# Transformer block: Fourier-domain running-sum attention, then tree-routed feed-forward layer

A Trainium2 kernel in raw Bass, and a series of changes to it. Each change is traced through the code, then its result is given.

The kernel walks 8192 tokens in 32 blocks of 256; `steps` runs `first`, then `step` for block 0, a `Fori` loop, and the last two blocks. For each block the tensor engine projects to Q, K and V in the Fourier domain, the magnitudes are normalised, K and V are bound by complex products, a running sum with `carry` accumulates them, and Q unbinds the sum before an inverse transform. One frequency is handled apart in the small `sp_` tiles, whose matmuls share `bank_i[1]`. A feed-forward part with eight trees follows, two of which fetch their leaf rows by indirect DMA. The scalar, vector, pool, tensor and sync engines each have their own instruction stream, work on fixed SBUF and PSUM buffers, and are ordered by named semaphores whose awaited counts grow with the block index.

## The inputs

The reference program's inputs, by name, type and shape:

~~~text
L0_attn_x: float32 [2, 4096, 512]
L0_attn_Wq: float32 [512, 512]
L0_attn_bq: float32 [512]
L0_attn_Wk: float32 [512, 512]
L0_attn_bk: float32 [512]
L0_attn_Wv: float32 [512, 512]
L0_attn_bv: float32 [512]
L0_ffn_W_in: float32 [2040, 512]
L0_ffn_b_in: float32 [2040]
L0_ffn_W_out: float32 [512, 2040]
~~~

## The kernel

This version passes the check below. Parts that the changes do not touch are left out, as marked.

~~~python
from contextlib import ExitStack
import concourse.bass as bass
from concourse import mybir
P = 128
D = 512
KT = D // P
SEQ = 4096
TOK = 8192
T = 256
J = T // P
NB = TOK // T
SEQ_BLOCKS = SEQ // T
TREES = 8
NODES = 255
INNER = 127
GATHERED = (0, 1)
LEAVES = len(GATHERED)
ROUNDS = ((0, 1),)
ROUND_OF = {g: rnd for rnd, part in enumerate(ROUNDS) for g in part}
COLUMN = {}
for _t in range(TREES):
    for _c in range(1 if _t in GATHERED else 2):
        COLUMN[_t, _c] = len(COLUMN)
DENSE = len(COLUMN)
WIDTH = DENSE * P
ROW, ROW_BIAS, ROW_OUT = 1028, 512, 516
HB = D // 2
QI = D // 4 - 1
INSIDE = [*range(1, QI + 1, 2), *range(2, QI + 1, 2)]
ODDS = (QI + 1) // 2
MIRRORED = ([m for m in INSIDE] + [HB - m for m in INSIDE] + [D - m for m in INSIDE] + [HB + m for m in INSIDE]
            + [0, D // 4, HB, 3 * D // 4])
HALVES = ([D // 4, *range(1, QI + 1)], [0, *(HB - m for m in range(1, QI + 1))],
          [3 * D // 4, *(D - m for m in range(1, QI + 1))], [HB, *(HB + m for m in range(1, QI + 1))])
FOLD_ROWS = [e for part in HALVES for e in part]
EVEN_COLS = HB + 1
COS_EVEN, COS_ODD = slice(0, QI + 2), slice(QI + 2, 2 * QI + 3)
SIN_ODD, SIN_EVEN = slice(2 * QI + 3, 3 * QI + 4), slice(3 * QI + 4, D)
ALU = mybir.AluOpType
ACT = mybir.ActivationFunctionType
# ... lines 41 to 45 left out
AX_X = mybir.AxisListType.X
RMAX = bass.bass_isa.ReduceOp.max
X_SCALE = 2.0 ** 11
LN_EPS = 1e-5
UNIT_EPS = 1e-8
ROOT_DOWN = 2.0 ** -28
ONE_EXP = 1 << 23
LEAST_EXP = 89
TOP = 14
A_DOWN = 2.0 ** -10
OFF_PATH = 2.0 ** 71
HELD = 3
TABLE_SCALE = 2.0 ** 14
IDFT_SCALE = 2.0 / D / TABLE_SCALE
Q, K, V, G_IN, G_OUT = range(5)
GROUPS = 5
PIECES = 4
FOLD_RING = 5
ARENA = 26128
def build(nc, x, wq, wk, wv, b_qkv, w_in_t, b_in_t, w_out_t, dft, eye, table_hi, table_lo, running_d,
          path_d, flags, keep_d, leaf_rows, leaf_ids, out):
    with ExitStack() as ctx:
        def sb(name, shape, dt=F32):
            return ctx.enter_context(nc.sbuf_tensor(name, shape, dt))
        def sem(name):
            return ctx.enter_context(nc.semaphore(name))
# ... lines 72 to 82 left out
        running = sb("running", [P, 2 * P + 3])
        upper, full, row_of = running[:, 0:P], running[:, P:2 * P], running[0:96, 2 * P:2 * P + 3]
        path = sb("path", [P, 2 * P], F16)
        flag = sb("flag", [P, 2])
# ... lines 87 to 100 left out
        one = sb("one", [P, 1])
        leaf_id = sb("leaf_id", [P, LEAVES], F16)
        on_leaf = sb("on_leaf", [P, LEAVES, T], F16)
        leaf_row = sb("leaf_row", [P, LEAVES, J], U32)
        leaf_dot = sb("leaf_dot", [P, LEAVES, J])
        leaf_act = sb("leaf_act", [P, LEAVES, J])
        mx = sb("mx", [P, GROUPS, 16])
        top = sb("top", [1, GROUPS])
# ... lines 109 to 114 left out
        def take(words):
            spot[0] += words
            return arena[:, spot[0] - words:spot[0]]
        raw = take(3 * 4 * T).rearrange("p (x c t) -> p x c t", x=3, c=4)
        sq = take(4 * T).rearrange("p (c t) -> p c t", c=4)
        mag = take(3 * 2 * T).rearrange("p (x c t) -> p x c t", x=3, c=2)
        prod = take(8 * T).rearrange("p (m c t) -> p m c t", m=4, c=2)
        cum = take(4 * T).rearrange("p (c t) -> p c t", c=4)
        z_hi = take(2 * T).bitcast(F16).rearrange("p (c t) -> p c t", c=4)
# ... lines 124 to 129 left out
        xn1 = take(J * D).rearrange("p (j d) -> p j d", j=J)
        xt = take(4 * T).bitcast(F16).rearrange("p (j h k t) -> p j h k t", j=J, h=2, k=KT)
        ffn_spot = spot[0]
        x2t = take(4 * T).bitcast(F16).rearrange("p (j h k t) -> p j h k t", j=J, h=2, k=KT)
        a_hi = take(DENSE * T // 2).bitcast(F16).rearrange("p (m t) -> p m t", m=DENSE)
        a_lo = take(DENSE * T // 2).bitcast(F16).rearrange("p (m t) -> p m t", m=DENSE)
        acts = take(HELD * 2 * T).rearrange("p (r t) -> p r t", r=HELD)
        fetched = take(LEAVES * J * ROW).rearrange("p (g j w) -> p g j w", g=LEAVES, j=J)
        y = fetched[:, 0, :, 0:D]
        xn_pair = sb("xn_pair", [P, J, 2, D], F16)
        odd = sb("odd", [P, J, 2 * QI + 2])
        dec = sb("dec", [P, HELD, T], BF16)
        sp_raw = sb("sp_raw", [96, T])
        sp_den = sb("sp_den", [P, J, 3])
        sp_hat = sb("sp_hat", [P, J, 3])
        sp_kv = sb("sp_kv", [P, J])
        sp_z = sb("sp_z", [P, J])
        sp_carry = sb("sp_carry", [P, 1])
        carry = sb("carry", [P, 4])
        nb1 = sb("nb1", [P, J])
        st1 = sb("st1", [P, J, 6])
        mv1 = sb("mv1", [P, J, 2])
        rs1 = sb("rs1", [P, J])
        st2 = sb("st2", [P, J, 6])
        mv2 = sb("mv2", [P, J, 2])
        rs2 = sb("rs2", [P, J])
        ffn_mem = arena[:, ffn_spot:ffn_spot + DENSE * D]
        wout_s = ffn_mem
        wnat_s = win_mem[:, 0:6144].rearrange("p (x k d) -> p x k d", x=3, k=KT)
        late = ffn_spot + DENSE * D
        dft_s = arena[:, late:late + 1024].rearrange("p (k f) -> p k f", k=2)
# ... lines 161 to 168 left out
        bank_p = [ctx.enter_context(nc.psum_tensor(f"bank_p{n}", [P, D], F32)) for n in range(2)]
        bank_l = [ctx.enter_context(nc.psum_tensor(f"bank_l{n}", [P, D], F32)) for n in range(4)]
        bank_i = [ctx.enter_context(nc.psum_tensor(f"bank_i{n}", [P, D], F32)) for n in range(J)]
        sp_rows = bank_i[1][:, 0:3 * J].rearrange("p (j q) -> p j q", q=3)
        sp_sums = bank_i[1][:, 8:8 + J + 1]
        sp_size = bank_i[1][:, 16:16 + 3 * J].rearrange("p (j q) -> p j q", q=3)
        fold_bank = [*bank_l[0:3], *bank_i]
# ... lines 176 to 217 left out
        raw_im = sem("raw_im")
        sq_ready = sem("sq_ready")
        ss_ready = sem("ss_ready")
        root_ready = sem("root_ready")
        den_ready = sem("den_ready")
        rinv_ready = sem("rinv_ready")
        kv_den_ready = sem("kv_den_ready")
        kv_rinv_ready = sem("kv_rinv_ready")
        k_hat_ready = sem("k_hat_ready")
        q_hat_ready = sem("q_hat_ready")
        sp_rows_full = sem("sp_rows_full")
        sp_abs_ready = sem("sp_abs_ready")
        sp_den_ready = sem("sp_den_ready")
        sp_inv_ready = sem("sp_inv_ready")
        sp_hat_ready = sem("sp_hat_ready")
        sp_kv_ready = sem("sp_kv_ready")
        sp_sums_full = sem("sp_sums_full")
        bound = sem("bound")
        cum_ready = sem("cum_ready")
        carry_ready = sem("carry_ready")
        z_prod = sem("z_prod")
        z_sum = sem("z_sum")
        sp_z_ready = sem("sp_z_ready")
        sp_carry_ready = sem("sp_carry_ready")
        z_hi_ready = sem("z_hi_ready")
        z_lo_ready = sem("z_lo_ready")
        idft_full = sem("idft_full")
        odd_ready = sem("odd_ready")
        folded = sem("folded")
        x1_unfolded = sem("x1_unfolded")
        x1_ready = sem("x1_ready")
# ... lines 249 to 262 left out
        leaf_row_ready = sem("leaf_row_ready")
        leaf_fetched = [sem(f"leaf_fetched{g}") for g in range(LEAVES)]
        leaf_dot_ready = sem("leaf_dot_ready")
        leaf_act_ready = sem("leaf_act_ready")
# ... lines 267 to 274 left out
        def steps(eng, first, step):
            first()
            step(0, True, True)
            with eng.Fori(1, NB - 2) as i:
                step(i, True, True)
            step(NB - 2, True, False)
            step(NB - 1, False, False)
        def chunks(flat):
            w = flat.shape[1] // PIECES
            return [flat[:, c * w:(c + 1) * w] for c in range(PIECES)]
        N_CONST = 6
# ... lines 286 to 289 left out
            def transpose(j, dst, done):
                sp.dma_start_transpose(out=dst[:, j].rearrange("p h k t -> p (h k) t"),
                                       in_=xn_pair[:, j].rearrange("p h d -> p (h d)")).then_inc(done, 16)
# ... lines 293 to 300 left out
            def first():
                sp.dma_start(win_s.rearrange("p (k w) -> p k w", k=KT),
                             w_in_t.rearrange("(k p) w -> p k w", p=P)).then_inc(win_in, 16)
                sp.dma_start(ident[:, :], eye).then_inc(win_in, 16)
                sp.wait_ge(x_loaded, 16)
                sp.dma_start(xr, xa).then_inc(xr_ready, 16)
                for j in range(J):
                    sp.wait_ge(xn1_lo_ready, j + 1)
                    transpose(j, xt, xt_ready)
                sp.wait_ge(ln1_done, J)
                sp.wait_ge(xr_ready, 16)
                sp.dma_start(xa, x_v[1]).then_inc(x_loaded, 16)
                sp.dma_start(wout_s.rearrange("p (m d) -> p m d", d=D), w_out_v).then_inc(wout_in, 16)
                sp.dma_start(keep[:, :], keep_d).then_inc(const_in, 16)
                sp.dma_start(tab_hi[:, :], table_hi).then_inc(const_in, 16)
                sp.dma_start(tab_lo[:, :], table_lo).then_inc(const_in, 16)
                sp.dma_start(running[:, :], running_d).then_inc(const_in, 16)
                sp.dma_start(path[:, :], path_d).then_inc(const_in, 16)
                sp.dma_start(leaf_id[:, :], leaf_ids).then_inc(const_in, 16)
                for j in range(J):
                    sp.wait_ge(proj_full, 6)
                    sp.wait_ge(xn1_lo_ready, J + j + 1)
                    transpose(j, xt, xt_ready)
            def held(value):
                return value if isinstance(value, int) else sp.snap(sp.to_reg(value))
# ... lines 326 to 363 left out
        def _(pe):
# ... lines 365 to 376 left out
            def bound_of(q):
# ... lines 378 to 380 left out
                pe.matmul(bank_l[3][:, 0:KT + 1], ones[:, :], mx[:, q, 0:KT + 1], start=True,
                          stop=True).then_inc(bound_full, 1)
            def fold_tile(q, m):
                g = q * KT + m
# ... lines 385 to 387 left out
                if m == 0:
                    pe.wait_ge(even_ready, q + 1)
                pe.matmul(bank[:, 0:EVEN_COLS], w_even[:, q, 0, d], dft_s[:, 0, 0:EVEN_COLS], start=True, stop=False)
                if m == 0:
                    pe.wait_ge(odd_rows_ready[q], 1)
                pe.matmul(bank[:, P:2 * P], w_odd[0:1, q, 1, d], ones[0:1, :], start=False, stop=False)
                pe.matmul(bank[:, 0:EVEN_COLS], w_even[:, q, 1, d], dft_s[:, 1, 0:EVEN_COLS], start=False, stop=True)
                pe.matmul(bank[:, EVEN_COLS:], w_odd[:, q, 0, d], dft_s[:, 0, EVEN_COLS:], start=True, stop=False)
                pe.matmul(bank[:, EVEN_COLS:], w_odd[:, q, 1, d], dft_s[:, 1, EVEN_COLS:], start=False,
                          stop=True).then_inc(fold_full, 1)
            def peaks_in_row(g):
                pe.wait_ge(peak_ready, 2 * (g - G_IN) + 1)
                pe.matmul(bank_l[3][0:1, 0:P], mxp[:, g:g + 1], ident[:, :], start=True, stop=True).then_inc(bound_full, 1)
            def peak_to_all(g):
                pe.wait_ge(peak_ready, 2 * (g - G_IN) + 2)
                pe.matmul(bank_l[3][:, 0:1], ones[0:1, :], top[0:1, g:g + 1], start=True, stop=True).then_inc(bound_full, 1)
            def products(bank, pairs, done):
                for n, (a, b) in enumerate(pairs):
# ... lines 406 to 450 left out
            def counts(i, t):
                pe.wait_ge(dec_ready, TREES * i + t + 1)
                for c in range(2):
                    mm = pe.matmul(bank_l[t % 4][:, c * T:(c + 1) * T], path[:, c * P:(c + 1) * P],
                                   dec[:, t % HELD, :], start=False, stop=(c == 1), skip_group_check=True)
                mm.then_inc(count_full, 1)
            def nyquist_rows(n):
                pe.wait_ge(raw_im, 3 * n + 3)
                if not isinstance(n, int) or n:
                    pe.wait_ge(x1_ready, J * n)
                for j in range(J):
                    mm = pe.matmul(sp_rows[:, j, :], sp_raw[:, j * P:(j + 1) * P], row_of, start=True, stop=True)
                mm.then_inc(sp_rows_full, 1)
            def nyquist_sums(n):
                pe.wait_ge(sp_kv_ready, n + 1)
                pe.matmul(sp_sums[:, 0:1], upper, sp_kv[:, 0:1], start=True, stop=True)
                pe.matmul(sp_sums[:, 1:2], upper, sp_kv[:, 1:2], start=True, stop=False)
                pe.matmul(sp_sums[:, 1:2], full, sp_kv[:, 0:1], start=False, stop=True)
                pe.matmul(sp_sums[:, 2:3], full, sp_kv[:, 0:1], start=True, stop=False)
                pe.matmul(sp_sums[:, 2:3], full, sp_kv[:, 1:2], start=False, stop=True).then_inc(sp_sums_full, 1)
            def leaf_rows_of(i, rnd):
                if rnd:
                    pe.wait_ge(leaf_row_ready, len(ROUNDS) * i + rnd)
                for g in ROUNDS[rnd]:
                    pe.wait_ge(leaf_ready, LEAVES * i + g + 1)
                    for j in range(J):
                        mm = pe.matmul(bank_i[0][:, J * g + j:J * g + j + 1], on_leaf[:, g, j * P:(j + 1) * P],
                                       leaf_id[:, g:g + 1], start=True, stop=True)
                mm.then_inc(leaf_row_full, 1)
            def down(i, j):
                tok = slice(j * P, (j + 1) * P)
                if isinstance(i, int) and i == 0:
                    pe.wait_ge(wout_hi_done, PIECES)
                    pe.wait_ge(wout_lo_done, PIECES)
                pe.wait_ge(act_ready, TREES * i + 5 + j)
# ... lines 486 to 512 left out
            def first():
                pe.wait_ge(cleared, 1)
                bias_fold()
                fold_tile(Q, 0)
                bound_of(Q)
                fold_tile(Q, 1)
                fold_tile(Q, 2)
                bound_of(K)
                fold_tile(Q, 3)
                bound_of(V)
                for m in range(KT):
                    fold_tile(K, m)
                pe.wait_ge(xt_ready, 16 * J)
                project(0, Q)
                pe.wait_ge(win_in, 16 * 3)
                peaks_in_row(G_IN)
                fold_tile(V, 0)
                peak_to_all(G_IN)
                for m in range(1, KT):
                    fold_tile(V, m)
                project(0, K)
                project(0, V)
                pe.wait_ge(const_in, 16 * N_CONST)
                nyquist_rows(0)
                peaks_in_row(G_OUT)
                nyquist_sums(0)
                peak_to_all(G_OUT)
                pe.wait_ge(z_hi_ready, 2)
                pe.wait_ge(z_lo_ready, 2)
                pe.wait_ge(sp_carry_ready, 1)
                for j in range(J):
                    inverse_transform(j)
# ... lines 545 to 582 left out
        def _(act):
            def std(n, mv, rs, have, done):
                act.wait_ge(have, J * (n + 1))
                act.activation(rs[:, :], mv[:, :, 1], ACT.Sqrt, bias=ln_eps[:, 0:1],
                               scale=X_SCALE ** -2).then_inc(done, 1)
# ... lines 588 to 593 left out
            def nyquist_size(n):
                act.wait_ge(sp_rows_full, n + 1)
                act.activation(sp_size, sp_rows, ACT.Abs).then_inc(sp_abs_ready, 1)
            def z_high(n):
                act.wait_ge(z_sum, n + 1)
                act.activation(z_hi[:, 0:2, :], prod[:, 0], ACT.Copy).then_inc(z_hi_ready, 1)
                act.activation(z_hi[:, 2:4, :], prod[:, 2], ACT.Copy).then_inc(z_hi_ready, 1)
            def high(n, xn, normalised, done):
                for j in range(J):
                    act.wait_ge(normalised, J * n + j + 1)
                    act.activation(xn_pair[:, j, 0, :], xn[:, j, :], ACT.Copy).then_inc(done, 1)
# ... lines 605 to 626 left out
            def root(n, q):
                act.wait_ge(ss_ready, 3 * n + q + 1)
                act.activation(mag[:, q], mag[:, q], ACT.Sqrt).then_inc(root_ready, 1)
# ... lines 630 to 635 left out
            def leaf_row_copy(i, rnd):
# ... lines 637 to 641 left out
                act.activation(leaf_row[:, g:g + n, :].rearrange("p g j -> p (g j)"),
                               bank_i[0][:, J * g:J * (g + n)], ACT.Copy).then_inc(leaf_row_ready, 1)
            def leaf_silu(i, g):
                act.wait_ge(leaf_dot_ready, LEAVES * i + g + 1)
                if not isinstance(i, int) or i:
                    act.wait_ge(leaf_added, LEAVES * (i - 1) + g + 1)
                for j in range(J):
                    ins = act.activation(leaf_act[:, g, j:j + 1], leaf_dot[:, g, j:j + 1], ACT.Silu,
                                         bias=fetched[:, g, j, ROW_BIAS:ROW_BIAS + 1], scale=1.0 / X_SCALE)
                ins.then_inc(leaf_act_ready, 1)
            def silu(i, t):
# ... lines 653 to 660 left out
                ins.then_inc(act_ready, 1)
            def act_high(i, t):
                act.wait_ge(act_ready, TREES * i + t + 1)
                if t == 0 and (not isinstance(i, int) or i):
                    act.wait_ge(out_full, J * i)
                m, wide = COLUMN[t, 0], 1 if t in GATHERED else 2
                act.activation(a_hi[:, m:m + wide, :],
                               acts[:, t % HELD, 0:wide * T].rearrange("p (c t) -> p c t", c=wide), ACT.Copy,
                               scale=s_act[:, 0:1]).then_inc(a_hi_ready, 1)
            def weight_high(src, dst, g, done):
                act.wait_ge(scaled, g + 1)
                act.activation(dst, src, ACT.Copy, scale=sc[:, g:g + 1]).then_inc(done, 1)
            def fold_high(g):
                q, m = g // KT, g % KT
                act.wait_ge(fold_full, g + 1)
                weight_high(fold_bank[g % FOLD_RING][:, :], wf_hi[:, q, m, :], q, wf_hi_done)
# ... lines 677 to 687 left out
            def abs_rows(src, width, column, pieces):
                if pieces:
                    act.wait_ge(rows_summed, pieces)
                act.activation(abs_s[:, 0:width], src, ACT.Abs, accum_out=column).then_inc(rows_summed, 1)
            def projection_rows(q):
                act.wait_ge(proj_in[q], 16)
                abs_rows(wnat_s[:, q].rearrange("p k d -> p (k d)"), KT * D, mx[:, q, 0:1], q)
            def win_rows(c):
                act.wait_ge(win_in, 16 * 3)
                abs_rows(chunks(win_s)[c], WIDTH, mx[:, G_IN, c:c + 1], 3 + c)
            def wout_rows(c):
                act.wait_ge(wout_in, 16)
                abs_rows(chunks(wout_s)[c], WIDTH, mx[:, G_OUT, c:c + 1], 3 + PIECES + c)
            def first():
                act.wait_ge(cleared, 2)
                act.activation(root_warm[:, :], ln_eps[:, :], ACT.Sqrt)
                projection_rows(Q)
                projection_rows(K)
                std(0, mv1, rs1, ln1_mv, ln1_std)
                fold_high(0)
                projection_rows(V)
                high(0, xn1, ln1_done, xn1_hi_ready)
                for m in range(1, KT):
                    fold_high(m)
                for c in range(PIECES):
                    win_rows(c)
                    fold_high(KT + c)
                act.wait_ge(consts_done, 1)
                evac_re(0, Q)
                evac_im(0, Q)
                square(0, Q)
                fold_high(2 * KT)
                root(0, Q)
                fold_high(2 * KT + 1)
                win_high(0)
                fold_high(2 * KT + 2)
                win_high(1)
                fold_high(2 * KT + 3)
                std(1, mv1, rs1, ln1_mv, ln1_std)
                evac_re(0, K)
                evac_im(0, K)
                square(0, K)
                win_high(2)
                root(0, K)
                win_high(3)
                evac_re(0, V)
                evac_im(0, V)
                square(0, V)
                nyquist_size(0)
                act.wait_ge(xt_ready, 16 * J)
                root(0, V)
                for c in range(PIECES):
                    wout_rows(c)
                high(1, xn1, ln1_done, xn1_hi_ready)
                act.wait_ge(z_sum, 1)
                act.activation(z_hi[:, 0:2, :], prod[:, 0], ACT.Copy).then_inc(z_hi_ready, 1)
                act.activation(z_hi[:, 2:4, :], prod[:, 2], ACT.Copy).then_inc(z_hi_ready, 1)
                wout_high(0)
                wout_high(1)
            def step(i, attn, nxt):
# ... lines 748 to 785 left out
                leaf(i, 1)
                act_high(i, 0)
                silu(i, 1)
                if attn:
                    nyquist_size(n)
                silu(i, 2)
                act_high(i, 1)
                act_high(i, 2)
                silu(i, 3)
                leaf_row_copy(i, 0)
                act_high(i, 3)
                silu(i, 4)
                act_high(i, 4)
                if nxt:
                    shifted(n + 1)
                silu(i, 5)
                act_high(i, 5)
                silu(i, 6)
                act_high(i, 6)
                silu(i, 7)
                if nxt:
                    act.wait_ge(x2t_ready, 16 * J * (i + 1))
                    high(n + 1, xn1, ln1_done, xn1_hi_ready)
                act_high(i, 7)
                if attn:
                    z_high(n)
                leaf_silu(i, 0)
                leaf_silu(i, 1)
            steps(act, first, step)
        @block.gpsimd
        def _(pool):
            pool.memset(ones[:, :], 1.0).then_inc(cleared, 1)
            pool.memset(one[:, :], 1.0)
            pool.memset(ln_eps[:, :], LN_EPS * X_SCALE ** -2).then_inc(cleared, 1)
            pool.memset(sp_raw[:, :], 1.0)
            pool.memset(carry[:, :], 0.0)
            pool.memset(sp_carry[:, :], 0.0).then_inc(cleared, 1)
            def sum_squares(n, q):
                pool.wait_ge(sq_ready, 3 * n + q + 1)
                pool.tensor_tensor(mag[:, q].rearrange("p c t -> p (c t)"), sq[:, 0:2].rearrange("p c t -> p (c t)"), sq[:, 2:4].rearrange("p c t -> p (c t)"), ALU.add).then_inc(ss_ready, 1)
            def add_eps(n, q):
                pool.wait_ge(consts_done, 1)
                pool.wait_ge(root_ready, 3 * n + q + 1)
                pool.tensor_scalar(mag[:, q], mag[:, q], eps_s[:, q:q + 1], 1.0 / ROOT_DOWN, ALU.add,
                                   ALU.mult).then_inc(den_ready, 1)
            def q_unit(n):
                pool.wait_ge(rinv_ready, 2 * n + 2)
                pool.tensor_tensor(raw[:, Q, 0:2], raw[:, Q, 0:2], mag[:, Q], ALU.mult)
                pool.tensor_tensor(raw[:, Q, 2:4], raw[:, Q, 2:4], mag[:, Q], ALU.mult).then_inc(q_hat_ready, 1)
            def bind(n):
                pool.wait_ge(k_hat_ready, n + 1)
                kr, ki, vr, vi = raw[:, K, 0:2], raw[:, K, 2:4], raw[:, V, 0:2], raw[:, V, 2:4]
                if not isinstance(n, int) or n:
                    pool.wait_ge(z_hi_ready, 2 * n)
                    pool.wait_ge(z_lo_ready, 2 * n)
                pool.tensor_tensor(prod[:, 0], kr, vr, ALU.mult)
                pool.tensor_tensor(prod[:, 1], ki, vi, ALU.mult)
                pool.tensor_tensor(prod[:, 2], kr, vi, ALU.mult)
                pool.tensor_tensor(prod[:, 3], ki, vr, ALU.mult).then_inc(bound, 1)
            def unbind(n):
                pool.wait_ge(cum_ready, n + 1)
                pool.wait_ge(q_hat_ready, n + 1)
                qr, qi, sr, si = raw[:, Q, 0:2], raw[:, Q, 2:4], cum[:, 0:2], cum[:, 2:4]
                pool.tensor_tensor(prod[:, 0], sr, qr, ALU.mult)
                pool.tensor_tensor(prod[:, 1], si, qi, ALU.mult)
                pool.tensor_tensor(prod[:, 2], si, qr, ALU.mult)
                pool.tensor_tensor(prod[:, 3], sr, qi, ALU.mult).then_inc(z_prod, 1)
            def z_sums(n):
                pool.wait_ge(z_prod, n + 1)
                pool.tensor_tensor(prod[:, 0], prod[:, 0], prod[:, 1], ALU.add)
                pool.tensor_tensor(prod[:, 2], prod[:, 2], prod[:, 3], ALU.subtract).then_inc(z_sum, 1)
            def z_low(n, h):
                pool.wait_ge(z_sum, n + 1)
                pool.wait_ge(z_hi_ready, 2 * n + h + 1)
                part = slice(2 * h, 2 * h + 2)
                pool.tensor_tensor(z_lo[:, part], prod[:, 2 * h], z_hi[:, part], ALU.subtract).then_inc(z_lo_ready, 1)
            def first():
                for q in (K, V):
                    pool.wait_ge(proj_in[q], 16)
                    pool.tensor_tensor(w_odd[:, q], wnat_s[:, q, 0:2], wnat_s[:, q, 2:4],
                                       ALU.subtract).then_inc(odd_rows_ready[q], 1)
                sum_squares(0, Q)
                add_eps(0, Q)
                q_unit(0)
                sum_squares(0, K)
                add_eps(0, K)
                sum_squares(0, V)
            def held(value):
                return value if isinstance(value, int) else pool.snap(pool.to_reg(value))
            def fetch(i, g):
                known, added, stored = held(len(ROUNDS) * i + ROUND_OF[g] + 1), held(LEAVES * i), held(16 * J * i)
                pool.wait_ge(consts_done, 1)
                pool.wait_ge(leaf_row_ready, known)
                if not isinstance(i, int) or i:
                    pool.wait_ge(leaf_added, added)
                    if g == 0:
                        pool.wait_ge(y_stored, stored)
                for j in range(J):
                    pool.indirect_dma_start(fetched[:, g, j, :], None, leaf_rows,
                                            bass.IndirectOffsetOnAxis(leaf_row[:, g, j:j + 1], 0)).then_inc(
                                                leaf_fetched[g], 16)
            def step(i, attn, nxt):
                n = i + 1
                if attn:
                    sum_squares(n, Q)
                    add_eps(n, Q)
                    sum_squares(n, K)
                    sum_squares(n, V)
                    add_eps(n, K)
                    q_unit(n)
                    bind(n)
# ... lines 897 to 905 left out
        def _(dve):
# ... lines 907 to 922 left out
            def next_stats(n):
                dve.wait_ge(x_loaded, 16 * (n + 1))
                stats(n, xa, st1, mv1, ln1_stat, ln1_mv)
# ... lines 926 to 931 left out
            def low_of(n, j, xn, have, done):
                dve.wait_ge(have, J * n + j + 1)
                dve.tensor_tensor(xn_pair[:, j, 1, :], xn[:, j, :], xn_pair[:, j, 0, :],
                                  ALU.subtract).then_inc(done, 1)
            def low(n, xn, have, done):
                for j in range(J):
                    low_of(n, j, xn, have, done)
            def q_inverse(n, h):
                dve.wait_ge(den_ready, 2 * n + Q + 1)
                dve.reciprocal(mag[:, Q, h], mag[:, Q, h]).then_inc(rinv_ready, 1)
            def kv_denominator(n):
                dve.wait_ge(den_ready, 2 * n + K + 1)
                dve.wait_ge(root_ready, 3 * n + V + 1)
                dve.scalar_tensor_tensor(out=mag[:, V], in0=mag[:, V], scalar=eps_s[:, V:V + 1], in1=mag[:, K],
                                         op0=ALU.add, op1=ALU.mult).then_inc(kv_den_ready, 1)
            def kv_inverse(n, h):
                dve.wait_ge(kv_den_ready, n + 1)
                dve.reciprocal(mag[:, V, h], mag[:, V, h]).then_inc(kv_rinv_ready, 1)
            def k_scale(n):
                dve.wait_ge(kv_rinv_ready, 2 * n + 2)
                for part in (slice(0, 2), slice(2, 4)):
                    ins = dve.scalar_tensor_tensor(out=raw[:, K, part], in0=raw[:, K, part], scalar=ROOT_DOWN,
                                                   in1=mag[:, V], op0=ALU.mult, op1=ALU.mult)
                ins.then_inc(k_hat_ready, 1)
            def nyquist_den(n):
                dve.wait_ge(sp_abs_ready, n + 1)
                dve.tensor_tensor(sp_den[:, :, :], sp_size, eps_sp[:, :, :], ALU.add).then_inc(sp_den_ready, 1)
            def nyquist_inverse(n):
                dve.wait_ge(sp_den_ready, n + 1)
                dve.reciprocal(sp_den[:, :, :], sp_den[:, :, :]).then_inc(sp_inv_ready, 1)
            def nyquist_unit(n):
                dve.wait_ge(sp_inv_ready, n + 1)
                dve.tensor_tensor(sp_hat[:, :, :], sp_rows, sp_den[:, :, :], ALU.mult).then_inc(sp_hat_ready, 1)
            def nyquist_bind(n):
                dve.wait_ge(sp_hat_ready, n + 1)
                dve.tensor_tensor(sp_kv[:, :], sp_hat[:, :, K], sp_hat[:, :, V], ALU.mult).then_inc(sp_kv_ready, 1)
            def nyquist_unbind(n):
                dve.wait_ge(sp_sums_full, n + 1)
                dve.scalar_tensor_tensor(out=sp_z[:, :], in0=sp_sums[:, 0:J], scalar=sp_carry[:, 0:1],
                                         in1=sp_hat[:, :, Q], op0=ALU.add, op1=ALU.mult).then_inc(sp_z_ready, 1)
            def nyquist_carry(n):
                dve.wait_ge(sp_z_ready, n + 1)
                dve.tensor_scalar(sp_carry[:, :], sp_sums[:, J:J + 1], sp_carry[:, 0:1], keep[:, bass.ds(n + 1, 1)],
                                  ALU.add, ALU.mult).then_inc(sp_carry_ready, 1)
            def running_sum(n):
                dve.wait_ge(bound, n + 1)
                if not isinstance(n, int) or n:
                    dve.wait_ge(carry_ready, n)
                for c in range(2):
                    dve.tensor_tensor_scan(cum[:, c, :], prod[:, 0, c], prod[:, 1, c], carry[:, c:c + 1],
                                           ALU.add, ALU.subtract)
                for c in range(2):
                    ins = dve.tensor_tensor_scan(cum[:, 2 + c, :], prod[:, 2, c], prod[:, 3, c],
                                                 carry[:, 2 + c:3 + c], ALU.add, ALU.add)
                ins.then_inc(cum_ready, 1)
            def carries(n):
                dve.wait_ge(cum_ready, n + 1)
                dve.tensor_scalar(carry[:, :], cum[:, :, T - 1], keep[:, bass.ds(n + 1, 1)], None,
                                  ALU.mult).then_inc(carry_ready, 1)
# ... lines 991 to 1006 left out
            def leaf_dots(i, g):
                dve.wait_ge(leaf_fetched[g], 16 * J * (i + 1))
                if not isinstance(i, int) or i:
                    dve.wait_ge(leaf_act_ready, LEAVES * (i - 1) + g + 1)
                for j in range(J):
                    row = fetched[:, g, j, 0:D]
# ... lines 1013 to 1015 left out
            def leaf_add(i, g):
                dve.wait_ge(leaf_act_ready, LEAVES * i + g + 1)
                if g:
                    dve.wait_ge(leaf_added, LEAVES * i + g)
                for j in range(J):
                    ins = dve.scalar_tensor_tensor(out=x1[:, j, :], in0=fetched[:, g, j, ROW_OUT:ROW_OUT + D],
                                                   scalar=leaf_act[:, g, j:j + 1], in1=x1[:, j, :], op0=ALU.mult,
                                                   op1=ALU.add)
                ins.then_inc(leaf_added, 1)
            def residual(i, j):
# ... lines 1026 to 1032 left out
                top, odds, evens = sp_z[:, j:j + 1], slice(0, ODDS), slice(ODDS, QI)
                for part, sign in ((odds, ALU.subtract), (evens, ALU.add)):
                    up, down = cos[:, part], cos[:, QI + part.start:QI + part.stop]
                    dve.scalar_tensor_tensor(out=up, in0=ce[:, part], scalar=top, in1=co[:, part], op0=sign, op1=ALU.add)
                    dve.scalar_tensor_tensor(out=down, in0=ce[:, part], scalar=top, in1=co[:, part], op0=sign,
                                             op1=ALU.subtract)
                dve.tensor_tensor(sin[:, 0:QI], so[:, 1:], se, ALU.add)
                dve.tensor_tensor(sin[:, QI:], so[:, 1:], se, ALU.subtract).then_inc(folded, 1)
                between = odd[:, j, QI:QI + 2]
                dve.scalar_tensor_tensor(out=xj[:, edge:edge + 2], in0=ce[:, QI:], scalar=top, in1=between, op0=ALU.add,
                                         op1=ALU.add)
                dve.scalar_tensor_tensor(out=xj[:, edge + 2:edge + 4], in0=ce[:, QI:], scalar=top, in1=between,
                                         op0=ALU.add, op1=ALU.subtract)
                dve.wait_ge(folded, J * i + j + 1)
                dve.tensor_tensor(xj[:, 0:2 * QI], cos, sin, ALU.add)
                dve.tensor_tensor(xj[:, 2 * QI:edge], cos, sin, ALU.subtract).then_inc(x1_unfolded, 1)
                dve.wait_ge(x1_unfolded, J * i + j + 1)
                dve.scalar_tensor_tensor(out=xj, in0=xj, scalar=IDFT_SCALE, in1=xr[:, j, :], op0=ALU.mult,
                                         op1=ALU.add).then_inc(x1_ready, 1)
            def result(i, j):
                dve.wait_ge(out_full, J * i + j + 1)
                dve.wait_ge(leaf_added, LEAVES * (i + 1))
                dve.scalar_tensor_tensor(out=y[:, j, :], in0=bank_l[j][:, :], scalar=s_out[:, 0:1], in1=x1[:, j, :],
                                         op0=ALU.mult, op1=ALU.add).then_inc(y_ready, 1)
            def even_rows(q):
                dve.wait_ge(proj_in[q], 16)
                dve.tensor_tensor(w_even[:, q], wnat_s[:, q, 0:2], wnat_s[:, q, 2:4], ALU.add).then_inc(even_ready, 1)
            def peak_of(g, n):
                dve.tensor_reduce(mxp[:, g:g + 1], mx[:, g, 0:n], AX_X, ALU.max).then_inc(peak_ready, 1)
            def peak_row(g):
                dve.wait_ge(bound_full, 3 + 2 * (g - G_IN) + 1)
                dve.tensor_reduce(top[0:1, g:g + 1], bank_l[3][0:1, 0:P], AX_X, ALU.max).then_inc(peak_ready, 1)
            def scale_group(g):
# ... lines 1066 to 1068 left out
                else:
                    dve.wait_ge(bound_full, g + 1)
                    bounds = bank_l[3][:, 0:KT + 1]
                dve.tensor_reduce(mxa[:, g:g + 1], bounds, AX_X, ALU.add).then_inc(grp_all, 1)
                dve.wait_ge(grp_all, g + 1)
                e = mxa[:, g:g + 1].bitcast(I32)
# ... lines 1075 to 1077 left out
                dve.wait_ge(grp_step, 2 * g + 2)
                dve.tensor_scalar(inv[:, g:g + 1].bitcast(I32), e, -float(TOP * ONE_EXP), None, ALU.add)
                dve.tensor_scalar(sc[:, g:g + 1].bitcast(I32), e, -1.0, float((254 + TOP) * ONE_EXP), ALU.mult,
                                  ALU.add).then_inc(scaled, 1)
            def weight_low(src, hi, lo, g, have, count, done):
                dve.wait_ge(have, count)
# ... lines 1084 to 1086 left out
            def fold_low(g):
                q, m = g // KT, g % KT
                weight_low(fold_bank[g % FOLD_RING][:, :], wf_hi[:, q, m, :], wf_lo[:, q, m, :], q, wf_hi_done, g + 1,
                           wf_lo_done)
            def win_low(c):
                weight_low(chunks(win_s)[c], chunks(win_hi.rearrange("p k w -> p (k w)"))[c],
                           chunks(win_lo.rearrange("p k w -> p (k w)"))[c], G_IN, win_hi_done, c + 1, win_lo_done)
# ... lines 1094 to 1119 left out
                dve.tensor_scalar(thr[:, :], thr[:, :], flag[:, 1:2], None, ALU.subtract).then_inc(ffn_consts_done, 1)
            def first_bind():
                dve.wait_ge(k_hat_ready, 1)
                kr, ki, vr, vi = raw[:, K, 0:2], raw[:, K, 2:4], raw[:, V, 0:2], raw[:, V, 2:4]
                dve.tensor_tensor(prod[:, 0], kr, vr, ALU.mult)
                dve.tensor_tensor(prod[:, 1], ki, vi, ALU.mult)
                dve.tensor_tensor(prod[:, 2], kr, vi, ALU.mult)
                dve.tensor_tensor(prod[:, 3], ki, vr, ALU.mult).then_inc(bound, 1)
            def first_unbind():
                dve.wait_ge(cum_ready, 1)
                dve.wait_ge(q_hat_ready, 1)
                qr, qi, sr, si = raw[:, Q, 0:2], raw[:, Q, 2:4], cum[:, 0:2], cum[:, 2:4]
                dve.tensor_tensor(prod[:, 0], sr, qr, ALU.mult)
                dve.tensor_tensor(prod[:, 1], si, qi, ALU.mult)
                dve.tensor_tensor(prod[:, 2], si, qr, ALU.mult)
                dve.tensor_tensor(prod[:, 3], sr, qi, ALU.mult).then_inc(z_prod, 1)
                dve.wait_ge(z_prod, 1)
                dve.tensor_tensor(prod[:, 0], prod[:, 0], prod[:, 1], ALU.add)
                dve.tensor_tensor(prod[:, 2], prod[:, 2], prod[:, 3], ALU.subtract).then_inc(z_sum, 1)
            def first_z_low():
                dve.wait_ge(z_hi_ready, 2)
                dve.tensor_tensor(z_lo[:, 0:2], prod[:, 0], z_hi[:, 0:2], ALU.subtract)
                dve.tensor_tensor(z_lo[:, 2:4], prod[:, 2], z_hi[:, 2:4], ALU.subtract).then_inc(z_lo_ready, 2)
            def first():
                dve.wait_ge(dft_in, 16 * 2)
                for q in (Q, K, V):
                    dve.tensor_reduce(mx[:, q, 1:KT + 1], b_nat[:, :, q:q + 1], AX_X, ALU.max, apply_absolute_value=True)
                dve.tensor_tensor(b_pair[:, :, 0, :], b_nat[:, 0:2, :], b_nat[:, 2:4, :], ALU.add)
                dve.tensor_tensor(b_pair[:, :, 1, :], b_nat[:, 0:2, :], b_nat[:, 2:4, :],
                                  ALU.subtract).then_inc(b_pair_ready, 1)
                even_rows(Q)
                dve.tensor_tensor(w_odd[:, Q], wnat_s[:, Q, 0:2], wnat_s[:, Q, 2:4],
# ... lines 1152 to 1173 left out
                dve.tensor_reduce(mx[:, G_IN, PIECES:PIECES + 1], bias_in[:, :, :].rearrange("p c t -> p (c t)"), AX_X,
                                  ALU.max, apply_absolute_value=True).then_inc(bias_peak_ready, 1)
                for g in range(3, 2 * KT):
                    fold_low(g)
# ... lines 1178 to 1217 left out
            def step(i, attn, nxt):
                n = i + 1
                if not isinstance(i, int) or i:
                    dve.wait_ge(y_ready, J * i)
                    dve.wait_ge(xn2_lo_ready, J * i)
                    dve.wait_ge(leaf_dot_ready, LEAVES * i)
                for j in range(J):
                    dve.wait_ge(idft_full, J * i + j + 1)
# ... lines 1226 to 1296 left out
    def angles(f, m):
        return 2 * np.pi * ((f[:, None] * np.asarray(m)[None, :]) % D) / D
# ... lines 1299 to 1339 left out
def kernel(L0_attn_x, L0_attn_Wq, L0_attn_bq, L0_attn_Wk, L0_attn_bk, L0_attn_Wv, L0_attn_bv, L0_ffn_W_in,
# ... lines 1341 to 1344 left out
    def tile_columns(b):
        return np.ascontiguousarray(np.asarray(b).reshape(D)[FOLD_ROWS].reshape(KT, P).T)
    def padded(w):
        return np.insert(w, INNER, 0, axis=-1)
    def dense(w):
        return np.concatenate([w[:, t, c * P:(c + 1) * P] for t, c in COLUMN], 1)
# ... lines 1351 to 1366 left out
    aps = [nc.dram_tensor(f"in_{name}", a.shape, mybir.dt.from_np(a.dtype), kind="ExternalInput").ap()
           for name, a in arrays.items()]
    out = nc.dram_tensor("out", (TOK, D), F32, kind="ExternalOutput").ap()
# ... lines 1370 to 1375 left out
~~~

## The check

Each version is built for the chip and then run in the instruction-level simulator with its race detector on. The run must end, and the outputs must be finite and agree with the reference within bounds. A version can fail by a data race (a PSUM bank conflict among them), a semaphore race, a deadlock, NaN or inf, wrong values, a read of memory that it has not written, or a refusal by the build. The simulator fills memory that was never written with NaN and refuses most reads of bytes that still belong to an earlier tile.

## Change 1, to the kernel above

~~~diff
--- before.py
+++ after.py
@@ -846,12 +846,15 @@
                 pool.wait_ge(cum_ready, n + 1)
                 pool.wait_ge(q_hat_ready, n + 1)
                 qr, qi, sr, si = raw[:, Q, 0:2], raw[:, Q, 2:4], cum[:, 0:2], cum[:, 2:4]
-                pool.tensor_tensor(prod[:, 0], sr, qr, ALU.mult)
-                pool.tensor_tensor(prod[:, 1], si, qi, ALU.mult)
-                pool.tensor_tensor(prod[:, 2], si, qr, ALU.mult)
+                pool.tensor_tensor(prod[:, 0], sr, qr, ALU.mult).then_inc(z_prod, 1)
+                pool.wait_ge(z_prod, 4 * n + 1)
+                pool.tensor_tensor(prod[:, 1], si, qi, ALU.mult).then_inc(z_prod, 1)
+                pool.wait_ge(z_prod, 4 * n + 2)
+                pool.tensor_tensor(prod[:, 2], si, qr, ALU.mult).then_inc(z_prod, 1)
+                pool.wait_ge(z_prod, 4 * n + 3)
                 pool.tensor_tensor(prod[:, 3], sr, qi, ALU.mult).then_inc(z_prod, 1)
             def z_sums(n):
-                pool.wait_ge(z_prod, n + 1)
+                pool.wait_ge(z_prod, 4 * n + 4)
                 pool.tensor_tensor(prod[:, 0], prod[:, 0], prod[:, 1], ALU.add)
                 pool.tensor_tensor(prod[:, 2], prod[:, 2], prod[:, 3], ALU.subtract).then_inc(z_sum, 1)
             def z_low(n, h):
@@ -1132,8 +1135,8 @@
                 dve.tensor_tensor(prod[:, 0], sr, qr, ALU.mult)
                 dve.tensor_tensor(prod[:, 1], si, qi, ALU.mult)
                 dve.tensor_tensor(prod[:, 2], si, qr, ALU.mult)
-                dve.tensor_tensor(prod[:, 3], sr, qi, ALU.mult).then_inc(z_prod, 1)
-                dve.wait_ge(z_prod, 1)
+                dve.tensor_tensor(prod[:, 3], sr, qi, ALU.mult).then_inc(z_prod, 4)
+                dve.wait_ge(z_prod, 4)
                 dve.tensor_tensor(prod[:, 0], prod[:, 0], prod[:, 1], ALU.add)
                 dve.tensor_tensor(prod[:, 2], prod[:, 2], prod[:, 3], ALU.subtract).then_inc(z_sum, 1)
             def first_z_low():
~~~

This makes each of the four multiplies in the pool's `unbind` increment `z_prod`, and each after the first wait for the one before, moves the wait in `z_sums` to `4 * n + 4`, and makes `first_unbind` add and await 4. Two things are to be checked: whether `z_prod` stands at `4 * n` whenever `unbind(n)` begins, and whether `z_sums(n)` starts only after all four products in `prod` are complete.

Block 0 is unbound on the vector engine, where the fourth multiply of `first_unbind` adds 4; each pool `unbind(n)` adds four times 1. `unbind(n)` waits for `cum_ready` at n + 1. `running_sum(n)` raises that after `bound` at n + 1, which `bind(n)` raises after waiting for `z_hi_ready` at 2 * n. The scalar engine adds two to `z_hi_ready` per block, the pair of block n - 1 behind `z_sum` at n. That count lies behind a wait for `z_prod` at 4 * n, in `first_unbind` for n = 1 and in `z_sums(n - 1)` afterwards. So `z_prod` stands at exactly 4 * n, and for n = 1 the new waits are for 5, 6 and 7.

Inside `unbind(n)` an increment attached to a multiply fires when that multiply completes. Each of the second, third and fourth multiplies is issued only after the count of the one before. The value 4 * n + 4 therefore comes from the fourth completion, with the other three already awaited. `z_sums(n)` waits for that value, so both of its sums read finished products.

Verdict: it passes the check.

Result: the version passed the check.

## Change 2, on top of change 1

~~~diff
--- before.py
+++ after.py
@@ -806,11 +806,10 @@
                 if nxt:
                     act.wait_ge(x2t_ready, 16 * J * (i + 1))
                     high(n + 1, xn1, ln1_done, xn1_hi_ready)
-                act_high(i, 7)
                 if attn:
                     z_high(n)
-                leaf_silu(i, 0)
-                leaf_silu(i, 1)
+                for g in range(LEAVES):
+                    leaf_silu(i, g)
             steps(act, first, step)
         @block.gpsimd
         def _(pool):
@@ -819,6 +818,7 @@
             pool.memset(ln_eps[:, :], LN_EPS * X_SCALE ** -2).then_inc(cleared, 1)
             pool.memset(sp_raw[:, :], 1.0)
             pool.memset(carry[:, :], 0.0)
+            pool.memset(sp_kv[:, :], 0.0)
             pool.memset(sp_carry[:, :], 0.0).then_inc(cleared, 1)
             def sum_squares(n, q):
                 pool.wait_ge(sq_ready, 3 * n + q + 1)
@@ -863,16 +863,16 @@
                 part = slice(2 * h, 2 * h + 2)
                 pool.tensor_tensor(z_lo[:, part], prod[:, 2 * h], z_hi[:, part], ALU.subtract).then_inc(z_lo_ready, 1)
             def first():
-                for q in (K, V):
+                for q in (V, Q):
                     pool.wait_ge(proj_in[q], 16)
                     pool.tensor_tensor(w_odd[:, q], wnat_s[:, q, 0:2], wnat_s[:, q, 2:4],
                                        ALU.subtract).then_inc(odd_rows_ready[q], 1)
+                sum_squares(0, K)
+                add_eps(0, K)
+                sum_squares(0, V)
                 sum_squares(0, Q)
                 add_eps(0, Q)
                 q_unit(0)
-                sum_squares(0, K)
-                add_eps(0, K)
-                sum_squares(0, V)
             def held(value):
                 return value if isinstance(value, int) else pool.snap(pool.to_reg(value))
             def fetch(i, g):
@@ -1135,8 +1135,8 @@
                 dve.tensor_tensor(prod[:, 0], sr, qr, ALU.mult)
                 dve.tensor_tensor(prod[:, 1], si, qi, ALU.mult)
                 dve.tensor_tensor(prod[:, 2], si, qr, ALU.mult)
-                dve.tensor_tensor(prod[:, 3], sr, qi, ALU.mult).then_inc(z_prod, 4)
-                dve.wait_ge(z_prod, 4)
+                dve.tensor_tensor(prod[:, 3], sr, qi, ALU.mult).then_inc(z_prod, 1)
+                dve.wait_ge(z_prod, 1)
                 dve.tensor_tensor(prod[:, 0], prod[:, 0], prod[:, 1], ALU.add)
                 dve.tensor_tensor(prod[:, 2], prod[:, 2], prod[:, 3], ALU.subtract).then_inc(z_sum, 1)
             def first_z_low():
~~~

This drops `act_high(i, 7)`, loops `leaf_silu`, clears `sp_kv`, reorders the pool's `first` with `w_odd` for V and Q, and returns `first_unbind` to a `z_prod` count of 1. Two things are to be checked: whether every `w_odd[:, q]` is written and signalled through `odd_rows_ready[q]` before `fold_tile` reads it, and whether `z_prod` reaches the counts awaited in `unbind` and `z_sums`.

On the vector engine, `first` writes `w_odd[:, Q]` with its own `dve.tensor_tensor`. `fold_tile(Q, 0)` waits for `odd_rows_ready[Q]` at 1. In the version it starts from, the pool loop covered K and V only, so Q's single count belongs to the vector engine's write. The loop over `(V, Q)` adds a second writer: the pool overwrites all of `w_odd[:, Q]` after waiting for `proj_in[V]` and `proj_in[Q]`. Neither wait names a count raised by the tensor engine. The matmul on `w_odd[0:1, q, 1, d]`, released by the vector engine's count, has no order against that write of the same bytes. This is a data race.

At least two stalls lie behind it. The pool no longer signals `odd_rows_ready[K]`, for which `fold_tile(K, 0)` waits. `first_unbind` leaves `z_prod` at 1, the first multiply of `unbind(1)` makes it 2, and the next wait asks for 5. A stalled engine leaves the others running, and the pool's write of Q needs just two loads, so the race is met first.

Verdict: it fails with a data race.

Result: the version failed with a data race.

~~~text
RaceCondition: Single-core race (core 0)
WRITE(arena) without proper synchronization with prior op READ(arena) which is PE instruction #11, but this WRITE is only synchronized with PE instructions through #0.
Prior Instruction I-259 :  PE Matmult wait:S[odd_rows_ready0]>=1 out=[dt.float32@bank_l0_set+128:[[512, 128], [1, 128]]] in=[dt.float32@arena_set+24192:[[26128, 1], [1, 128]], dt.float32@arena_set+3584:[[26128, 1], [1, 128]]] start_tensor_calc=False stop_tensor_calc=False tile_size=(32, 128) tile_position=(0, 0) 
Current Instruction I-3079 :  PL TensorTensor wait:S[proj_in0]>=16 out=[dt.float32@arena_set+3072:[[26128, 128], [1, 1024]]] in=[dt.float32@win_mem_set:[[7168, 128], [1, 1024]], dt.float32@win_mem_set+1024:[[7168, 128], [1, 1024]]] op=AluOpType.subtract  update:S[odd_rows_ready0]++1
~~~

## Change 3, on top of change 1

~~~diff
--- before.py
+++ after.py
@@ -142,7 +142,7 @@
         sp_raw = sb("sp_raw", [96, T])
         sp_den = sb("sp_den", [P, J, 3])
         sp_hat = sb("sp_hat", [P, J, 3])
-        sp_kv = sb("sp_kv", [P, J])
+        sp_kv = sb("sp_kv", [P, 2 * J + 1])
         sp_z = sb("sp_z", [P, J])
         sp_carry = sb("sp_carry", [P, 1])
         carry = sb("carry", [P, 4])
@@ -230,6 +230,7 @@
         sp_den_ready = sem("sp_den_ready")
         sp_inv_ready = sem("sp_inv_ready")
         sp_hat_ready = sem("sp_hat_ready")
+        sp_bound = sem("sp_bound")
         sp_kv_ready = sem("sp_kv_ready")
         sp_sums_full = sem("sp_sums_full")
         bound = sem("bound")
@@ -819,6 +820,7 @@
             pool.memset(ln_eps[:, :], LN_EPS * X_SCALE ** -2).then_inc(cleared, 1)
             pool.memset(sp_raw[:, :], 1.0)
             pool.memset(carry[:, :], 0.0)
+            pool.memset(sp_kv[:, :], 0.0)
             pool.memset(sp_carry[:, :], 0.0).then_inc(cleared, 1)
             def sum_squares(n, q):
                 pool.wait_ge(sq_ready, 3 * n + q + 1)
@@ -967,7 +969,10 @@
                 dve.tensor_tensor(sp_hat[:, :, :], sp_rows, sp_den[:, :, :], ALU.mult).then_inc(sp_hat_ready, 1)
             def nyquist_bind(n):
                 dve.wait_ge(sp_hat_ready, n + 1)
-                dve.tensor_tensor(sp_kv[:, :], sp_hat[:, :, K], sp_hat[:, :, V], ALU.mult).then_inc(sp_kv_ready, 1)
+                dve.tensor_tensor(sp_kv[:, 0:2], sp_hat[:, :, K], sp_hat[:, :, V], ALU.mult)
+                dve.tensor_tensor(sp_kv[:, 3:4], sp_hat[:, 0, K:K + 1], sp_hat[:, 0, V:V + 1], ALU.mult).then_inc(sp_bound, 1)
+                dve.wait_ge(sp_bound, n + 1)
+                dve.tensor_tensor(sp_kv[:, 4:5], sp_kv[:, 0:1], sp_kv[:, 1:2], ALU.add).then_inc(sp_kv_ready, 1)
             def nyquist_unbind(n):
                 dve.wait_ge(sp_sums_full, n + 1)
                 dve.scalar_tensor_tensor(out=sp_z[:, :], in0=sp_sums[:, 0:J], scalar=sp_carry[:, 0:1],
~~~

This widens `sp_kv` to five columns, clears it on the pool engine, and has `nyquist_bind` also write columns 3 and 4, with a wait on the new `sp_bound` before the last write. Two things are to be checked: whether the memset of `sp_kv` is ordered before the writes of `nyquist_bind(0)`, and whether `sp_kv[:, 0:2]` is complete when the add into column 4 reads it.

The pool issues the memset of `sp_kv` before `sum_squares(0, Q)`, which raises `ss_ready` to 1. The GPSIMD reference in the Trainium skill says that a core starts the next instruction when its share of the last is done, and that an instruction completes when all eight cores are done; this count therefore covers the memset. `root(0, Q)` on the scalar engine waits for it. `nyquist_size(0)` stands behind `root(0, Q)` in that queue and raises `sp_abs_ready`. From there `nyquist_den`, `nyquist_inverse` and `nyquist_unit` lead by their own counts to `sp_hat_ready`, for which `nyquist_bind(0)` waits. The memset precedes its writes.

In `nyquist_bind(n)` the vector engine writes columns 0 and 1, then column 3 with an increment of `sp_bound`. That is one increment per call, and the wait is for n + 1. The queue is strictly first in, first out, so the count on the second multiply comes after the first multiply. The add into column 4 follows that wait and reads two finished columns. `sp_kv_ready` now sits on this add, the last write, so `nyquist_sums` is released after all of them.

Verdict: it passes the check.

Result: the version passed the check.

## Change 4, to the kernel above

~~~diff
--- before.py
+++ after.py
@@ -1132,8 +1132,8 @@
                 dve.tensor_tensor(prod[:, 0], sr, qr, ALU.mult)
                 dve.tensor_tensor(prod[:, 1], si, qi, ALU.mult)
                 dve.tensor_tensor(prod[:, 2], si, qr, ALU.mult)
-                dve.tensor_tensor(prod[:, 3], sr, qi, ALU.mult).then_inc(z_prod, 1)
-                dve.wait_ge(z_prod, 1)
+                dve.tensor_tensor(prod[:, 3], sr, qi, ALU.mult).then_inc(z_prod, 4)
+                dve.wait_ge(z_prod, 4)
                 dve.tensor_tensor(prod[:, 0], prod[:, 0], prod[:, 1], ALU.add)
                 dve.tensor_tensor(prod[:, 2], prod[:, 2], prod[:, 3], ALU.subtract).then_inc(z_sum, 1)
             def first_z_low():
~~~

This changes the increment of `z_prod` in `first_unbind` from 1 to 4, and the wait after it from 1 to 4. Two things are to be checked: whether the additions in `first_unbind` start only after its four products are complete, and whether the wait for `n + 1` in `z_sums(n)` can be met only once the last multiply of `unbind(n)` has finished.

In `first_unbind` the only increment of `z_prod` is attached to the fourth multiply, and the vector engine's queue is strictly first in, first out. The count goes from 0 to 4 in one addition when that multiply completes, and the wait asks for 4. The additions there start after all four products.

On the pool, `unbind(n)` still adds 1, on its last multiply, and `z_sums(n)` still waits for n + 1. Take n = 1: `z_prod` already stands at 4 before `unbind(1)` has multiplied anything, and the wait in `z_sums(1)` asks for 2. It is met at once. For later blocks the count before `unbind(n)` is 4 + (n - 1) = n + 3, also above n + 1, so the wait never holds the pool back.

Thus the add reads `prod[:, 0]` with no awaited completion of the multiply that wrote it, a data race under the check. The stale read described in the Trainium skill's GPSIMD reference concerns partitions written by a different core; here each core reads its own 16, so it is the check's ordering rule that is broken.

Verdict: it fails with a data race.

Result: the version failed with a data race.

~~~text
RaceCondition: Single-core race (core 0)
READ(arena) without proper synchronization with prior op WRITE(arena) which is Pool instruction #36, but this READ is only synchronized with Pool instructions through #31.
Prior Instruction I-3142 :  PL TensorTensor wait:S[q_hat_ready]>=2 out=[dt.float32@arena_set+5632:[[26128, 128], [1, 512]]] in=[dt.float32@arena_set+7680:[[26128, 128], [1, 512]], dt.float32@arena_set:[[26128, 128], [1, 512]]] op=AluOpType.mult 
Current Instruction I-3147 :  PL TensorTensor wait:S[z_prod]>=2 out=[dt.float32@arena_set+5632:[[26128, 128], [1, 512]]] in=[dt.float32@arena_set+5632:[[26128, 128], [1, 512]], dt.float32@arena_set+6144:[[26128, 128], [1, 512]]] op=AluOpType.add 
~~~

## Change 5, on top of change 3

~~~diff
--- before.py
+++ after.py
@@ -464,11 +464,8 @@
                 mm.then_inc(sp_rows_full, 1)
             def nyquist_sums(n):
                 pe.wait_ge(sp_kv_ready, n + 1)
-                pe.matmul(sp_sums[:, 0:1], upper, sp_kv[:, 0:1], start=True, stop=True)
-                pe.matmul(sp_sums[:, 1:2], upper, sp_kv[:, 1:2], start=True, stop=False)
-                pe.matmul(sp_sums[:, 1:2], full, sp_kv[:, 0:1], start=False, stop=True)
-                pe.matmul(sp_sums[:, 2:3], full, sp_kv[:, 0:1], start=True, stop=False)
-                pe.matmul(sp_sums[:, 2:3], full, sp_kv[:, 1:2], start=False, stop=True).then_inc(sp_sums_full, 1)
+                pe.matmul(sp_sums[:, 0:3], upper, sp_kv[:, 0:3], start=True, stop=False)
+                pe.matmul(sp_sums[:, 0:3], full, sp_kv[:, 2:5], start=False, stop=True).then_inc(sp_sums_full, 1)
             def leaf_rows_of(i, rnd):
                 if rnd:
                     pe.wait_ge(leaf_row_ready, len(ROUNDS) * i + rnd)
~~~

This replaces the five one-column matmuls in `nyquist_sums` with two three-column matmuls, over `sp_kv[:, 0:3]` with `upper` and `sp_kv[:, 2:5]` with `full`. Two things are to be checked: whether `sp_kv[:, 2:3]` is zero and columns 3 and 4 hold the required terms at every read, and whether the second matmul accumulates onto the first in all three columns of `sp_sums`.

`nyquist_bind` writes columns 0 and 1, then 3, then 4; the pool memset is the sole writer of column 2. That memset precedes `sum_squares(0, Q)` on the pool, whose `ss_ready` releases `root(0, Q)`; `nyquist_size(0)` follows on the scalar engine, and its `sp_abs_ready` leads through the vector engine's chain to `sp_kv_ready`. `nyquist_sums(n)` waits for that at n + 1, raised by the add into column 4, the last write. The two matmuls stand where the five stood and `sp_sums_full` is still on the last, so the order that kept the next bind off columns 0 and 1 keeps it off columns 3 and 4 as well. Every read finds k0, k1, 0, k0 and k0 + k1, where k0 and k1 are the two products.

The first matmul has `start=True` and writes three columns of `bank_i[1]`; the second has `start=False` on the same three. The Trainium skill's PSUM page says that the first clears the written-bits of the bank and sets those of its columns, and that a later matmul adds where the bit is set. The columns become upper·k0 + 0, upper·k1 + full·k0, and 0 + full·(k0 + k1), which are, up to rounding, the sums the five matmuls gave. The clearing leaves data alone, and `sp_rows` is a finished group, so nothing else in the bank is lost.

Verdict: it passes the check.

Result: the version passed the check.
